# A change to a kernel

A Trainium2 kernel in raw Bass. Each change is traced through the code before it is run; then its result is given, and at the end why.

## The inputs

From the reference program:

~~~python
kernel_name = 'mk_vit_tower_d1_tok_img1024_r4_f1b3a9'
~~~

The reference program's inputs, by name, type and shape:

~~~text
x: float32 [32, 3, 96, 96]
L0_tok_W: float32 [256, 768]
L0_tok_b: float32 [256]
L0_tok_class_token: float32 [1, 1, 256]
L0_tok_pos_embedding: float32 [1, 37, 256]
L0_attn_ln1_w: float32 [256]
L0_attn_ln1_b: float32 [256]
L0_attn_q_w: float32 [256, 256]
L0_attn_q_b: float32 [256]
L0_attn_k_w: float32 [256, 256]
L0_attn_k_b: float32 [256]
L0_attn_v_w: float32 [256, 256]
L0_attn_v_b: float32 [256]
L0_attn_o_w: float32 [256, 256]
L0_attn_o_b: float32 [256]
L0_attn_ln2_w: float32 [256]
L0_attn_ln2_b: float32 [256]
L0_attn_fc_w: float32 [1024, 256]
L0_attn_fc_b: float32 [1024]
L0_attn_proj_w: float32 [256, 1024]
L0_attn_proj_b: float32 [256]
L0_ffn_gate_w: float32 [16, 256]
L0_ffn_Wg: float32 [16, 1024, 256]
L0_ffn_Wu: float32 [16, 1024, 256]
L0_ffn_Wd: float32 [16, 256, 1024]
L0_ffn_Sg: float32 [512, 256]
L0_ffn_Su: float32 [512, 256]
L0_ffn_Sd: float32 [256, 512]
~~~

## The kernel

This version passes the check below. Parts that the changes do not touch are left out, as marked.

~~~python
from contextlib import ExitStack
import numpy as np
import concourse.bass as bass
from concourse import mybir
P = 128
IMAGES, GRID, PATCH_K = 32, 36, 768
SEQ = GRID + 1
T = IMAGES * SEQ
TILES = -(-T // P)
TP = TILES * P
D = 256
# ... lines 12 to 18 stand in the diff
C = int(T * 2.0 / E)
HC = C // 2
SH = 512
SC = SH // P
ROW = D + E
BASE = SEQ + 2
BITS = 30
NOWHERE = 4096.0
PAIRS = MC // 2
WGU = 2 * KC * MLP
# ... lines 29 to 32 left out
K_ID, K_TRI = 0, P
K_CHUNK = 2 * P
K_PART = K_CHUNK + TILES * E
K_LIM = K_PART + TILES * E
K_IOTA = K_LIM + TILES * E
KCOLS = K_IOTA + HC
# ... lines 39 to 44 left out
AX = mybir.AxisListType.X
class Step:
    def __init__(self, i, c):
        self.i, self.c, self.par = i, c, c % 2
# ... lines 49 to 54 left out
    def off(self, k):
        return Step(self.i, self.c + k)
    def times(self, per, plus):
        return self.i * (2 * per) + (self.c * per + plus)
def vit_tower(nc, patches, sel, wtok, base, wqkv, bqkv, wo, bo, wfc, wproj, bproj, cols, gate,
              wsh, wsd, wex, consts, out):
    with ExitStack() as ctx:
        def sb(name, shape, dt=F32):
            return ctx.enter_context(nc.sbuf_tensor(name, shape, dt))
        def sem(name):
            return ctx.enter_context(nc.semaphore(name))
# ... lines 66 to 72 stand in the diff
        kst = sb("kst", [P, KCOLS])
        ident = kst[:, K_ID:K_ID + P]
# ... lines 75 to 89 left out
        wsh_s = sb("wsh_s", [P, KC, 2 * SH])
        wsd_s = sb("wsd_s", [P, SC, D])
# ... lines 92 to 94 left out
        h_all = sb("h_all", [P, TILES, D])
# ... lines 96 to 105 left out
        x2T = sb("x2T", [P, KC, P])
        attnT = sb("attnT", [P, KC, P])
        hidT = sb("hidT", [P, MC, P])
# ... lines 109 to 119 stand in the diff
        mx = sb("mx", [P, TILES])
        score = sb("score", [P, TILES, E])
        sums = sb("sums", [P, TILES])
        cand = sb("cand", [P, E], I32)
        flip = sb("flip", [P, E], I32)
        cmp = sb("cmp", [P, TILES, E], BF16)
        ge = sb("ge", [P, TILES, 2, E], BF16)
        gef = sb("gef", [P, 2, TILES, E])
# ... lines 128 to 136 stand in the diff
        o_init = [sb(f"o_init{b}", [P, D]) for b in range(2)]
        slot_g = [sb(f"slot_g{b}_{k}", [HC, 1], U32) for b in range(2) for k in range(2)]
        slot_s = [sb(f"slot_s{b}_{k}", [HC, 1], U32) for b in range(2) for k in range(2)]
# ... lines 140 to 152 left out
        w_in = {n: sem(f"in_{n}") for n in ("consts", "tok", "qkv", "o", "fc", "proj", "moe")}
# ... lines 154 to 158 left out
        init_out = [sem(f"init_out{b}") for b in range(2)]
        ones_made, casts_made = sem("ones_made"), sem("casts_made")
        tok_done, h_copied = sem("tok_done"), sem("h_copied")
        a_stats, a_rstd, x0_made, xh_made = sem("a_stats"), sem("a_rstd"), sem("x0_made"), sem("xh_made")
# ... lines 163 to 168 stand in the diff
        fc_done, hid_made = sem("fc_done"), sem("hid_made")
        proj_done, hx_made, h2_made = sem("proj_done"), sem("hx_made"), sem("h2_made")
        f_stats, f_rstd, y_made = sem("f_stats"), sem("f_rstd"), sem("y_made")
        y_turned, yT_made = sem("y_turned"), sem("yT_made")
        v_passed, p_passed = sem("v_passed"), sem("p_passed")
        v_chain, p_chain = sem("v_chain"), sem("p_chain")
        logits_done, centred, exps_made, scores_made = sem("logits_done"), sem("centred"), sem("exps_made"), sem("scores_made")
        cmp_made, counted = sem("cmp_made"), sem("counted")
        split_made, prefixed = sem("split_made"), sem("prefixed")
        digits_made, hot_made, slots_done, slots_made = sem("digits_made"), sem("hot_made"), sem("slots_done"), sem("slots_made")
        sgu_done, sgel_made, shid_made = sem("sgu_done"), sem("sgel_made"), sem("shid_made")
        sd_done, init_made = sem("sd_done"), sem("init_made")
        slot_copied = sem("slot_copied")
        row_in = [sem(f"row_in{b}") for b in range(2)]
        x_turned, xgT_made = sem("x_turned"), sem("xgT_made")
        egu_done, egel_made, ehid_made = sem("egu_done"), sem("egel_made"), sem("ehid_made")
# ... lines 185 to 192 stand in the diff
                sp.dma_start(patch_s[s.par][:], patches[s.n]).then_inc(patch_in[s.par], 16)
                sp.dma_start(sel_s[s.par][:], sel[s.n]).then_inc(patch_in[s.par], 16)
            load_patch(Step(0, 0))
            sp.dma_start(wtok_s[:], wtok).then_inc(w_in["tok"], 16)
# ... lines 197 to 203 left out
            def load_gu(s, e):
                sp.dma_start(wex_s[s.par][:, 0:WGU], wex[e, :, 0:WGU]).then_inc(gu_in[s.par], 16)
            def load_dn(s, e):
                sp.dma_start(wex_s[s.par][:, WGU:WEX], wex[e, :, WGU:WEX]).then_inc(dn_in[s.par], 16)
# ... lines 208 to 232 stand in the diff
                sp.wait_ge(init_made, t + 1)
                sp.dma_start(out[t * P:(t + 1) * P, :], o_init[t % 2][:]).then_inc(init_out[t % 2], 16)
            with sp.Fori(0, E // 2 - 1) as i:
                for u in range(2):
# ... lines 237 to 239 left out
                    sp.wait_ge(down_done, s.times(1, 1))
                    load_dn(s, s.n + 2)
        @block.gpsimd
        def _(gp):
# ... lines 244 to 252 stand in the diff
                gp.tensor_scalar(tmp[:, k:k + 1], var, EPS, None, ALU.add).then_inc(p_chain, 1)
                gp.wait_ge(p_chain, base_count(1))
                return gp.tensor_tensor(rstd[:, k:k + 1], tmp[:, k:k + 1], nhalf[:], ALU.pow)
            def norm_c(s, at):
                gp.wait_ge(c_stats, s.times(1, 1))
# ... lines 258 to 263 stand in the diff
                gp.wait_ge(p_chain, at(3))
                gp.tensor_tensor(tmp[:, 5:6], tmp[:, 4:5], mv[:, 0, 1:2], ALU.mult).then_inc(p_chain, 1)
                gp.wait_ge(p_chain, at(4))
                inverse_root(3, tmp[:, 5:6], lambda k: at(4 + k)).then_inc(a_rstd, 1)
            def norm_f(s, at):
                gp.wait_ge(f_stats, s.times(1, 1))
                inverse_root(2, mv[:, 2, 1:2], at).then_inc(f_rstd, 1)
            def sum_hx(s):
# ... lines 272 to 292 stand in the diff
                norm_f(s, lambda k: count + 1 + k)
                count += 2
# ... lines 295 to 328 left out
        def _(act):
# ... lines 330 to 333 left out
            def copy_h(s):
                act.wait_ge(tok_done, s.times(1, 1))
                act.activation(h_all[:, s.n, :], ps_tok[:, 0:D], ACT.Copy).then_inc(h_copied, 1)
            def scale_xh(s):
                act.wait_ge(x0_made, s.times(1, 1))
                act.activation(xh[s.par][:], x_all[:, s.n, :], ACT.Copy, scale=rstd[:, 3:4]).then_inc(xh_made, 1)
# ... lines 340 to 344 left out
            def turn_xn(s):
                act.wait_ge(xh_turned, s.times(1, 1))
                affine(xnT, COL_LN1W, COL_LN1B).then_inc(xnT_made, 1)
            def qkv(s):
# ... lines 349 to 355 stand in the diff
            def turn_attn(s):
                act.wait_ge(attn_turned, s.times(1, 1))
                act.activation(attnT[:].rearrange("p k t -> p (k t)"), ps_tr[:, 0:D], ACT.Copy).then_inc(attnT_made, 1)
            def turn_x2(s):
                act.wait_ge(x2_turned, s.times(1, 1))
                affine(x2T, COL_LN2W, COL_LN2B).then_inc(x2T_made, 1)
            def gelu(s):
                for g in range(2):
                    act.wait_ge(fc_done, s.times(2, g + 1))
                    for k in range(4):
                        m = 4 * g + k
                        last = act.activation(hidT[:, m, :], ps_fc[g][:, k * P:(k + 1) * P], ACT.Gelu,
                                              bias=colc[:, COL_FCB + m:COL_FCB + m + 1])
                    last.then_inc(hid_made, 1)
            def turn_y(s):
                act.wait_ge(y_turned, s.times(1, 1))
                act.activation(yT[:, :, bass.ds(s.n * P, P)], ps_tr[:, 0:D].rearrange("p (k t) -> p k t", k=KC),
                               ACT.Copy).then_inc(yT_made, 1)
# ... lines 374 to 409 stand in the diff
                               ACT.Copy).then_inc(xgT_made, 1)
# ... lines 411 to 418 left out
            def expert(s, first, last):
# ... lines 420 to 435 left out
        def _(ve):
            ve.wait_ge(w_in["consts"], 32)
            ve.tensor_copy(tri_b[:], kst[:, K_TRI:K_TRI + P]).then_inc(casts_made, 1)
            def moments(k, src, at, done):
                ve.sem_inc(v_passed, 1)
                ve.bn_stats(stats[:, k, :], src).then_inc(v_chain, 1)
# ... lines 442 to 471 stand in the diff
            def a_scale(s):
                ve.wait_ge(a_rstd, s.times(1, 1))
                ve.wait_ge(a_stats, s.times(1, 1))
                ve.tensor_scalar(x_all[:, s.n, :], h_all[:, s.n, :], mv[:, 0, 0:1], rstd[:, 0:1],
                                 ALU.subtract, ALU.mult).then_inc(x0_made, 1)
# ... lines 477 to 492 left out
            def f_scale(s, has_older):
                ve.wait_ge(f_rstd, s.times(1, 1))
                ve.wait_ge(f_stats, s.times(1, 1))
                if has_older:
                    ve.wait_ge(y_out[s.par], s.half * 16)
                ve.tensor_scalar(y_s[s.par][:], h_all[:, s.n, :], mv[:, 2, 0:1], rstd[:, 2:3],
                                 ALU.subtract, ALU.mult).then_inc(y_made, 1)
# ... lines 500 to 581 stand in the diff
                chain += 1
                ins.then_inc(v_chain, 1)
                ve.wait_ge(v_chain, chain)
# ... lines 585 to 591 left out
            link(ve.tensor_tensor(score[:], score[:], sums[:].unsqueeze(2).to_broadcast([P, TILES, E]), ALU.mult))
            lim = kst[:, K_LIM:K_LIM + TILES * E].rearrange("p (t e) -> p t e", e=E)
# ... lines 594 to 624 stand in the diff
            link(ve.tensor_tensor(pos[:], pf[:, :, 1, :], cgt[:].unsqueeze(1).to_broadcast([P, TILES, E]), ALU.add))
# ... lines 626 to 632 left out
            for k, col in enumerate((K_CHUNK, K_PART)):
                v = kst[:, col:col + TILES * E].rearrange("p (t e) -> p t e", e=E)
                for b in range(2):
# ... lines 636 to 659 stand in the diff
                ve.wait_ge(egel_made, s.times(PAIRS, p + 1))
                ve.tensor_tensor(hexT[:, 2 * p:2 * p + 2, :].rearrange("p m c -> p (m c)"),
                                 ps_up[p % 2][:, 0:2 * C], gel[p % 2], ALU.mult).then_inc(ehid_made, 1)
# ... lines 663 to 668 left out
            def weigh(s):
# ... lines 670 to 674 left out
                ve.wait_ge(weight_made, s.times(2, 2))
# ... lines 676 to 692 stand in the diff
                expert(Step(i, 3), False, False)
                expert(Step(i, 4), False, False)
# ... lines 695 to 699 left out
        def _(pe):
# ... lines 701 to 704 left out
            def embed(s):
                pe.wait_ge(patch_in[s.par], s.half * 32 + 32)
                if not (isinstance(s.n, int) and s.n == 0):
                    pe.wait_ge(h_copied, s.times(1, 0))
                pe.matmul(ps_tok[:, 0:D], sel_s[s.par][:], base_s[:], start=True, stop=False)
                for k in range(TKC):
                    last = pe.matmul(ps_tok[:, 0:D], patch_s[s.par][:, k, :], wtok_s[:, k, :], start=False, stop=(k == TKC - 1))
                last.then_inc(tok_done, 1)
# ... lines 713 to 746 left out
            def project_mlp(s):
# ... lines 748 to 754 left out
                last.then_inc(proj_done, 1)
# ... lines 756 to 824 stand in the diff
            g = ge[:].rearrange("p t k e -> p (t k e)")
            pe.matmul(ps_prefix[:, 0:TILES * n], tri_b[:], g, start=True, stop=False)
            for t in range(TILES - 1):
                left = TILES - 1 - t
                pe.matmul(ps_prefix[:, (t + 1) * n:TILES * n].rearrange("p (t c) -> p t c", c=n), ones_b[:],
                          g[:, t * n:(t + 1) * n].unsqueeze(1).to_broadcast([P, left, n]),
                          start=False, stop=(t == TILES - 2))
# ... lines 832 to 850 stand in the diff
                pe.wait_ge(row_in[s.par], s.half * 32 + 32)
# ... lines 852 to 856 left out
            def gate_up(s, p):
# ... lines 858 to 862 left out
                for w, dst in ((0, ps_gate), (KC * MLP, ps_up)):
                    for x in range(2):
                        m = 2 * p + x
                        for k in range(KC):
                            lo = w + k * MLP + m * P
# ... lines 868 to 870 left out
            def down(s, p):
# ... lines 872 to 874 left out
                for m in (2 * p, 2 * p + 1):
                    for k in range(KC):
                        lo = WGU + m * D + k * P
# ... lines 878 to 881 left out
            def turn_eo(s):
# ... lines 883 to 910 stand in the diff
            expert(Step(0, E - 1), False, True)
            down(Step(0, E - 1), PAIRS - 1)
            turn_eo(Step(0, E - 1))
def _lay_out(inp):
# ... lines 915 to 924 left out
    sel[np.where(t % SEQ == 0, SEQ + 1, SEQ), t] = 1
    a["sel"] = np.ascontiguousarray(sel.reshape(BASE, TILES, P).transpose(1, 0, 2))
# ... lines 927 to 933 stand in the diff
    a["wo"], a["bo"] = chunks(f["L0_attn_o_w"]), f["L0_attn_o_b"][None]
# ... lines 935 to 968 left out
~~~

## The check

Each version is built for the chip and then run in the instruction-level simulator with its race detector on. The run must end, and the outputs must be finite and agree with the reference within bounds. A version can fail by a data race, a semaphore race, a deadlock, NaN or inf, wrong values, a read of memory that it has not written, or a refusal by the build. The simulator fills memory that was never written with NaN and refuses most reads of bytes that still belong to an earlier tile.

## Change 1, to the kernel above

~~~diff
--- before.py
+++ after.py
@@ -12,7 +12,7 @@
 KC = D // P
 TKC = PATCH_K // P
 H, HD = 16, 16
-HE = HD + 1
+HH = H // 2
 MLP = 1024
 MC = MLP // P
 E = 16
@@ -66,7 +66,10 @@
         bank = [ctx.enter_context(nc.psum_tensor(f"bank{n}", [P, 512], F32)) for n in range(8)]
         ps_tok, ps_tr, ps_qk, ps_v, ps_o = bank[0], bank[1], bank[2], bank[3], bank[4]
         ps_fc, ps_proj = (bank[5], bank[6]), bank[7]
-        ps_logit, ps_count, ps_prefix, ps_slot = bank[0], bank[1], bank[0], bank[1]
+        ps_num = bank[0][:, D:D + HH * HD]
+        ps_logit, ps_count, ps_prefix, ps_slot = bank[0], bank[1], bank[0], bank[1][:, E:5 * E]
+        ps_shared = (bank[2], bank[3], bank[5], bank[6])
+        ps_sd = [bank[b][:, h * D:(h + 1) * D] for b in (4, 7, 5, 6) for h in range(2)]
         ps_gate, ps_up, ps_down = (bank[2], bank[5]), (bank[3], bank[6]), (bank[4], bank[7])
         ps_xt, ps_ot = bank[0], bank[1]
         rows = nc.dram_tensor("token_rows", (TP, ROW), F32).ap()
@@ -109,11 +112,12 @@
         neg = sb("neg", [P, 2 * D])
         expo = sb("expo", [P, 2 * D])
         qk = [sb(f"qk{b}", [P, 2 * D]) for b in range(2)]
-        vx = [sb(f"vx{b}", [P, HE, H]) for b in range(2)]
+        vx = [sb(f"vx{b}", [P, HD, H]) for b in range(2)]
         scratch = sb("scratch", [P, SC * TP])
-        prod = scratch[:, 0:HD * HE * H]
-        kv = sb("kv", [P, HE, HD])
-        num = sb("num", [P, H, HE])
+        prod = [scratch[:, g * HH * D:(g + 1) * HH * D] for g in range(2)]
+        qkt = sb("qkt", [P, H, H])
+        num = sb("num", [P, HH, HD])
+        den = sb("den", [P, H])
         rden = sb("rden", [P, H])
         attn = sb("attn", [P, D])
         yT = sb("yT", [P, KC, TP])
@@ -128,9 +132,10 @@
         pos = sb("pos", [P, TILES, E])
         pos2 = sb("pos2", [P, TILES, E])
         cgt = sb("cgt", [P, E])
-        onehot = sb("onehot", [P, TILES, E // 4, HC], BF16)
+        onehot = [sb(f"onehot{b}", [P, TILES, 2, HC], BF16) for b in range(2)]
         digits = sb("digits", [P, TILES, E, 4], BF16)
         slotf = sb("slotf", [HC, E, 4])
+        warm = sb("warm", [1, 1])
         slot = sb("slot", [HC, E, 2], U32)
         gel_sh = sb("gel_sh", [P, 512])
         hshT = scratch[:].rearrange("p (m t) -> p m t", m=SC)
@@ -163,6 +168,7 @@
         xh_turned, xnT_made = sem("xh_turned"), sem("xnT_made")
         qkv_done, neg_made, exp_made, v_made = sem("qkv_done"), sem("neg_made"), sem("exp_made"), sem("v_made")
         qk_made, attn_made = sem("qk_made"), sem("attn_made")
+        prod_made, num_done = sem("prod_made"), sem("num_done")
         attn_turned, attnT_made, o_done = sem("attn_turned"), sem("attnT_made"), sem("o_done")
         x1_made, c_stats, c_rstd, x2_made = sem("x1_made"), sem("c_stats"), sem("c_rstd"), sem("x2_made")
         x2_turned, x2T_made = sem("x2_turned"), sem("x2T_made")
@@ -185,8 +191,13 @@
         down_done, eoT_made, e_turned, eo_made = sem("down_done"), sem("eoT_made"), sem("e_turned"), sem("eo_made")
         scattered, weight_made = sem("scattered"), sem("weight_made")
         block = ctx.enter_context(nc.Block())
-        SPAN = [(0, 512), (512, 512), (1024, 256)]
-        SHARED = [(lo, n, m) for lo, n in SPAN for m in range(SC)]
+        SPAN = 2 * P
+        SHARED = [(lo, m) for lo in range(0, TP, SPAN) for m in range(SC)]
+        EARLY = 3
+        FILL = [4 * (len(SHARED) - EARLY) * r // BITS for r in range(BITS + 1)]
+        HIDE = {r: [j for j in range(EARLY, len(SHARED))
+                    if min(q for q in range(BITS) if FILL[q + 1] >= 4 * (j - EARLY + 1)) + 2 == r]
+                for r in range(BITS + 2)}
         @block.sync
         def _(sp):
             def load_patch(s):
@@ -208,25 +219,25 @@
             def store_y(s):
                 sp.wait_ge(y_made, s.times(1, 1))
                 sp.dma_start(rows[bass.ds(s.n * P, P), 0:D], y_s[s.par][:]).then_inc(y_out[s.par], 16)
-            def turn(s, first, last):
-                if not last:
-                    sp.wait_ge(tok_done, s.times(1, 1))
-                    load_patch(s.off(2))
-                if not first:
-                    store_y(s.off(-1))
-            turn(Step(0, 0), True, False)
+            def next_patch(s):
+                sp.wait_ge(tok_done, s.times(1, -1))
+                load_patch(s)
+            next_patch(Step(0, 2))
             sp.dma_start(gate_s[:], gate).then_inc(w_in["moe"], 16)
             sp.dma_start(wsh_s[:], wsh).then_inc(w_in["moe"], 16)
             sp.dma_start(wsd_s[:], wsd).then_inc(w_in["moe"], 16)
-            turn(Step(0, 1), False, False)
+            next_patch(Step(0, 3))
+            next_patch(Step(0, 4))
             for e in range(2):
                 load_gu(Step(0, e), e)
                 load_dn(Step(0, e), e)
-            with sp.Fori(0, 3) as i:
-                turn(Step(i, 2), False, False)
-                turn(Step(i, 3), False, False)
-            for c in range(TILES - 2, TILES + 1):
-                turn(Step(0, c), False, True)
+            with sp.Fori(0, 2) as i:
+                for c in (1, 2):
+                    next_patch(Step(i, c + 4))
+                    store_y(Step(i, c - 1))
+            next_patch(Step(0, TILES - 1))
+            for t in range(4, TILES):
+                store_y(Step(0, t))
             sp.wait_ge(scores_made, 1)
             sp.dma_start(rows[:, D:ROW].rearrange("(t p) e -> p t e", p=P), score[:]).then_inc(score_out, 16)
             for t in range(TILES):
@@ -244,9 +255,7 @@
             gp.memset(ones_row[:], 1.0)
             gp.memset(nhalf[:], -0.5)
             gp.memset(ones_b[:], 1.0)
-            for b in range(2):
-                last = gp.memset(vx[b][:], 1.0)
-            last.then_inc(ones_made, 1)
+            gp.memset(warm[:], 0.0).then_inc(ones_made, 1)
             gp.wait_ge(ones_made, 1)
             def inverse_root(k, var, base_count):
                 gp.sem_inc(p_passed, 1)
@@ -258,6 +267,7 @@
                 inverse_root(1, mv[:, 1, 1:2], at).then_inc(c_rstd, 1)
             def norm_a(s, at):
                 gp.wait_ge(a_stats, s.times(1, 1))
+                gp.wait_ge(xh_made, s.times(1, 0))
                 inverse_root(0, mv[:, 0, 1:2], at).then_inc(p_chain, 1)
                 gp.wait_ge(p_chain, at(2))
                 gp.tensor_tensor(tmp[:, 4:5], rstd[:, 0:1], rstd[:, 0:1], ALU.mult).then_inc(p_chain, 1)
@@ -272,21 +282,20 @@
                 gp.wait_ge(x1_made, s.times(1, 1))
                 gp.wait_ge(h2_made, s.times(1, 0))
                 gp.tensor_tensor(hx[:], h_all[:, s.n, :], x_all[:, s.n, :], ALU.add).then_inc(hx_made, 1)
-            norm_a(Step(0, 0), lambda k: k)
-            def turn(s, first):
-                at = lambda k: s.times(7, 3 + k)
-                if not first:
-                    norm_c(s.off(-1), at)
-                    sum_hx(s.off(-1))
-                norm_a(s.off(1), (lambda k: at(1 + k)) if not first else (lambda k: 5 + k))
-                if not first:
-                    norm_f(s.off(-1), lambda k: at(6 + k))
-            turn(Step(0, 0), True)
-            with gp.Fori(0, (TILES - 2) // 2) as i:
-                turn(Step(i, 1), False)
-                turn(Step(i, 2), False)
-            count = 3 + 7 * (TILES - 1)
-            for c in (TILES - 1, TILES):
+            for t in range(3):
+                norm_a(Step(0, t), lambda k, t=t: 5 * t + k)
+            def turn(s):
+                at = lambda k: s.times(7, 8 + k)
+                norm_c(s.off(-1), at)
+                sum_hx(s.off(-1))
+                norm_a(s.off(2), lambda k: at(1 + k))
+                norm_f(s.off(-1), lambda k: at(6 + k))
+            with gp.Fori(0, 3) as i:
+                turn(Step(i, 1))
+                turn(Step(i, 2))
+            turn(Step(0, 7))
+            count = 8 + 7 * 8
+            for c in (TILES - 2, TILES - 1, TILES):
                 s = Step(0, c - 1)
                 norm_c(s, lambda k: count + k)
                 sum_hx(s)
@@ -349,7 +358,7 @@
                 act.wait_ge(qkv_done, s.times(1, 1))
                 act.wait_ge(qk_made, s.times(1, 0))
                 act.activation(neg[:], ps_qk[:], ACT.Relu, scale=-1.0).then_inc(neg_made, 1)
-                act.activation(vx[s.par][:, 0:HD, :].rearrange("p e h -> p (e h)"), ps_v[:, 0:D],
+                act.activation(vx[s.par][:].rearrange("p e h -> p (e h)"), ps_v[:, 0:D],
                                ACT.Copy).then_inc(v_made, 1)
                 act.wait_ge(neg_made, s.times(1, 1))
                 act.activation(expo[:], neg[:], ACT.Exp, scale=-1.0).then_inc(exp_made, 1)
@@ -374,36 +383,52 @@
             act.wait_ge(w_in["consts"], 32)
             copy_h(Step(0, 0))
             scale_xh(Step(0, 0))
+            copy_h(Step(0, 1))
             turn_xn(Step(0, 0))
             act.wait_ge(ones_made, 1)
             qkv(Step(0, 0))
-            def turn(s, first, last):
-                if not first:
+            scale_xh(Step(0, 1))
+            def turn(s, prev, nxt, third):
+                if prev:
                     turn_attn(s.off(-1))
-                if not last:
-                    copy_h(s.off(1))
-                if not first:
+                if nxt:
+                    turn_xn(s.off(1))
+                    qkv(s.off(1))
+                if third:
+                    copy_h(s.off(2))
+                if prev:
                     turn_x2(s.off(-1))
                     gelu(s.off(-1))
-                if not last:
-                    scale_xh(s.off(1))
-                    turn_xn(s.off(1))
-                    qkv(s.off(1))
-                if not first:
+                if third:
+                    scale_xh(s.off(2))
+                if prev:
                     turn_y(s.off(-1))
-            turn(Step(0, 0), True, False)
-            with act.Fori(0, (TILES - 2) // 2) as i:
-                turn(Step(i, 1), False, False)
-                turn(Step(i, 2), False, False)
-            turn(Step(0, TILES - 1), False, True)
-            turn(Step(0, TILES), False, True)
+            def gelu_shared(j):
+                act.wait_ge(sgu_done, j + 1)
+                if j >= 2:
+                    act.wait_ge(shid_made, j - 1)
+                act.activation(gel_sh[:, (j % 2) * SPAN:(j % 2 + 1) * SPAN], ps_shared[j % 4][:, 0:SPAN],
+                               ACT.Gelu).then_inc(sgel_made, 1)
+            turn(Step(0, 0), False, True, True)
+            with act.Fori(0, 3) as i:
+                turn(Step(i, 1), True, True, True)
+                turn(Step(i, 2), True, True, True)
+            turn(Step(0, 7), True, True, True)
+            turn(Step(0, 8), True, True, False)
+            turn(Step(0, 9), True, False, False)
+            s9 = Step(0, TILES - 1)
+            turn_attn(s9)
+            gelu_shared(0)
+            gelu_shared(1)
+            turn_x2(s9)
+            gelu(s9)
+            gelu_shared(2)
+            act.activation(warm[:], warm[:], ACT.Exp)
+            turn_y(s9)
             act.wait_ge(centred, 1)
             act.activation(score[:], score[:], ACT.Exp).then_inc(exps_made, 1)
-            for j, (lo, n, m) in enumerate(SHARED):
-                act.wait_ge(sgu_done, j + 1)
-                if j:
-                    act.wait_ge(shid_made, j)
-                act.activation(gel_sh[:, 0:n], ps_gate[j % 2][:, 0:n], ACT.Gelu).then_inc(sgel_made, 1)
+            for j in range(EARLY, len(SHARED)):
+                gelu_shared(j)
             def turn_x(s):
                 act.wait_ge(x_turned, s.times(1, 1))
                 act.activation(xgT[s.par].rearrange("p k c -> p (k c)"), ps_xt[:, 0:KC * C],
@@ -442,30 +467,33 @@
                 ve.wait_ge(v_chain, at(1))
                 ve.sem_inc(v_passed, 1)
                 ve.bn_aggr(mv[:, k, :], stats[:, k, :]).then_inc(done, 1)
-            def half_kv_product(s, g, at):
-                if g == 0:
-                    ve.wait_ge(v_made, s.times(1, 1))
-                n = HD // 2
-                k = qk[s.par][:, D:2 * D].rearrange("p (d h) -> p d h", h=H)[:, g * n:(g + 1) * n]
-                ve.tensor_tensor(prod4[:, g * n:(g + 1) * n], k.unsqueeze(2).to_broadcast([P, n, HE, H]),
-                                 vx[s.par][:].unsqueeze(1).to_broadcast([P, n, HE, H]), ALU.mult).then_inc(v_chain, 1)
-            def half_kv_sum(s, g, at):
-                n = HD // 2
+            def heads(ap, g):
+                return ap.rearrange("p (h d) -> p h d", d=HD)[:, g * HH:(g + 1) * HH]
+            def qk_product(s, g):
+                q = heads(qk[s.par][:, 0:D], g).unsqueeze(2).to_broadcast([P, HH, H, HD])
+                k = qk[s.par][:, D:2 * D].rearrange("p (j d) -> p j d", d=HD).unsqueeze(1).to_broadcast([P, HH, H, HD])
+                ve.tensor_tensor(prod[g].rearrange("p (h j d) -> p h j d", h=HH, j=H), q, k, ALU.mult).then_inc(v_chain, 1)
+            def qk_sum(s, g, at):
                 ve.wait_ge(v_chain, at)
-                ve.tensor_reduce(kv[:].rearrange("p e d -> p d e")[:, g * n:(g + 1) * n], prod4[:, g * n:(g + 1) * n],
+                ve.tensor_reduce(qkt[:, g * HH:(g + 1) * HH, :], prod[g].rearrange("p (h j d) -> p h j d", h=HH, j=H),
                                  AX, ALU.add).then_inc(v_chain, 1)
-            def half_out_product(s, g, at):
-                n = H // 2
+            def v_product_pe(s, at):
+                ve.wait_ge(v_made, s.times(1, 1))
                 ve.wait_ge(v_chain, at)
-                q = qk[s.par][:, 0:D].rearrange("p (h d) -> p h d", d=HD)[:, g * n:(g + 1) * n]
-                ve.tensor_tensor(prodo[:, g * n:(g + 1) * n], q.unsqueeze(2).to_broadcast([P, n, HE, HD]),
-                                 kv[:].unsqueeze(1).to_broadcast([P, n, HE, HD]), ALU.mult).then_inc(v_chain, 1)
-            def half_out_sum(s, g, at):
-                n = H // 2
+                a = qkt[:, HH:, :].rearrange("p h j -> p j h").unsqueeze(3).to_broadcast([P, H, HH, HD])
+                v = vx[s.par][:].rearrange("p e j -> p j e").unsqueeze(2).to_broadcast([P, H, HH, HD])
+                ve.tensor_tensor(prod[1].rearrange("p (j h e) -> p j h e", j=H, h=HH), a, v, ALU.mult).then_inc(prod_made, 1)
+            def v_product(s, at):
                 ve.wait_ge(v_chain, at)
-                ve.tensor_reduce(num[:, g * n:(g + 1) * n, :], prodo[:, g * n:(g + 1) * n], AX, ALU.add).then_inc(v_chain, 1)
-            prod4 = prod.rearrange("p (d e h) -> p d e h", d=HD, e=HE)
-            prodo = prod.rearrange("p (h e d) -> p h e d", h=H, e=HE)
+                a = qkt[:, 0:HH, :].unsqueeze(2).to_broadcast([P, HH, HD, H])
+                v = vx[s.par][:].unsqueeze(1).to_broadcast([P, HH, HD, H])
+                ve.tensor_tensor(prod[0].rearrange("p (h e j) -> p h e j", h=HH, e=HD), a, v, ALU.mult).then_inc(v_chain, 1)
+            def v_sum(s, at):
+                ve.wait_ge(v_chain, at)
+                ve.tensor_reduce(num[:], prod[0].rearrange("p (h e j) -> p h e j", h=HH, e=HD), AX, ALU.add).then_inc(v_chain, 1)
+            def divide(s, g, src):
+                return ve.tensor_tensor(heads(attn[:], g), src, rden[:, g * HH:(g + 1) * HH].unsqueeze(2).to_broadcast([P, HH, HD]),
+                                        ALU.mult)
             def a_moments(s, at):
                 ve.wait_ge(h_copied, s.times(1, 1))
                 moments(0, h_all[:, s.n, :], at, a_stats)
@@ -500,82 +528,86 @@
             def combine(s):
                 ve.wait_ge(exp_made, s.times(1, 1))
                 ve.scalar_tensor_tensor(qk[s.par][:], ps_qk[:], 0.0, expo[:], ALU.max, ALU.add).then_inc(qk_made, 1)
-            ve.wait_ge(ones_made, 1)
             a_moments(Step(0, 0), lambda k: k)
             a_scale(Step(0, 0))
+            a_moments(Step(0, 1), lambda k: 1 + k)
+            a_scale(Step(0, 1))
             combine(Step(0, 0))
-            CHAIN = 12
-            def turn(s, first, last, attend=True):
-                at0 = 1 if first else None
-                at = (lambda k: 1 + k) if first else (lambda k: s.times(CHAIN, k - 1))
+            CHAIN = 11
+            def turn(s, at, prev, nxt, third):
                 n = 0
-                if attend:
-                    ve.wait_ge(qk_made, s.times(1, 1))
-                    half_kv_product(s, 0, None)
+                def gain():
+                    nonlocal n
                     n += 1
-                    p0 = n
-                if not first:
+                    return at(n)
+                ve.wait_ge(qk_made, s.times(1, 1))
+                qk_product(s, 1)
+                product1 = gain()
+                qk_product(s, 0)
+                product0 = gain()
+                if prev:
                     c_moments(s.off(-1), lambda k, n=n: at(n + k))
-                    n += 1
-                if attend:
-                    half_kv_product(s, 1, None)
-                    n += 1
-                    p1 = n
-                if not first:
+                    gain()
+                qk_sum(s, 1, product1)
+                sum1 = gain()
+                if prev:
                     c_scale(s.off(-1))
-                if attend:
-                    half_kv_sum(s, 0, at(p0))
-                    n += 1
-                if not last:
-                    a_moments(s.off(1), lambda k, n=n: at(n + k))
-                    n += 1
-                if attend:
-                    half_kv_sum(s, 1, at(p1))
-                    n += 1
-                    k1 = n
-                if not last:
-                    a_scale(s.off(1))
-                if attend:
-                    half_out_product(s, 0, at(k1))
-                    n += 1
-                    o0 = n
-                    half_out_product(s, 1, at(k1))
-                    n += 1
-                    o1 = n
-                if not first:
+                qk_sum(s, 0, product0)
+                sum0 = gain()
+                v_product_pe(s, sum1)
+                if third:
+                    a_moments(s.off(2), lambda k, n=n: at(n + k))
+                    gain()
+                ve.wait_ge(v_chain, sum0)
+                ve.tensor_reduce(den[:], qkt[:], AX, ALU.add).then_inc(v_chain, 1)
+                summed = gain()
+                if nxt:
+                    combine(s.off(1))
+                if third:
+                    a_scale(s.off(2))
+                v_product(s, sum0)
+                product0 = gain()
+                ve.wait_ge(v_chain, summed)
+                ve.reciprocal(rden[:], den[:]).then_inc(v_chain, 1)
+                gain()
+                if prev:
                     f_moments(s.off(-1), lambda k, n=n: at(n + k))
-                    n += 1
-                if attend:
-                    half_out_sum(s, 0, at(o0))
-                    n += 1
-                if not first:
-                    f_scale(s.off(-1), True if not isinstance(s.n, int) else s.n >= 3)
-                if attend:
-                    half_out_sum(s, 1, at(o1))
-                    n += 1
-                    ve.wait_ge(v_chain, at(n))
-                    ve.reciprocal(rden[:], num[:, :, HD]).then_inc(v_chain, 1)
-                    n += 1
-                    ve.wait_ge(v_chain, at(n))
-                    ve.tensor_tensor(attn[:].rearrange("p (h e) -> p h e", h=H), num[:, :, 0:HD],
-                                     rden[:].unsqueeze(2).to_broadcast([P, H, HD]), ALU.mult).then_inc(attn_made, 1)
-                if not last:
-                    combine(s.off(1))
+                    gain()
+                v_sum(s, product0)
+                done = gain()
+                if prev:
+                    f_scale(s.off(-1), not isinstance(s.n, int) or s.n >= 3)
+                ve.wait_ge(v_chain, done)
+                divide(s, 0, num[:])
+                ve.wait_ge(num_done, s.times(1, 1))
+                divide(s, 1, ps_num.rearrange("p (h e) -> p h e", e=HD)).then_inc(attn_made, 1)
                 return n
-            n0 = turn(Step(0, 0), True, False)
-            assert n0 == 10
-            turn(Step(0, 1), False, False)
-            turn(Step(0, 2), False, False)
-            with ve.Fori(0, 3) as i:
-                turn(Step(i, 3), False, False)
-                turn(Step(i, 4), False, False)
-            turn(Step(0, TILES - 1), False, True)
-            chain = CHAIN * (TILES - 1) - 1 + 11
+            chain = 2
+            chain += turn(Step(0, 0), lambda k: 2 + k, False, True, True)
+            assert chain == CHAIN
+            at = lambda s: lambda k: s.times(CHAIN, k)
+            for c in (1, 2):
+                turn(Step(0, c), at(Step(0, c)), True, True, True)
+            with ve.Fori(0, 2) as i:
+                for c in (3, 4):
+                    turn(Step(i, c), at(Step(i, c)), True, True, True)
+            turn(Step(0, 7), at(Step(0, 7)), True, True, True)
+            chain = CHAIN * 8
+            chain += turn(Step(0, 8), lambda k: CHAIN * 8 + k, True, True, False)
+            chain += turn(Step(0, 9), lambda k, c=chain: c + k, True, False, False)
+            def shared_hidden(j):
+                lo, m = SHARED[j]
+                ve.wait_ge(sgel_made, j + 1)
+                ve.tensor_tensor(hshT[:, m, lo:lo + SPAN], ps_shared[j % 4][:, SPAN:2 * SPAN],
+                                 gel_sh[:, (j % 2) * SPAN:(j % 2 + 1) * SPAN], ALU.mult).then_inc(shid_made, 1)
             s9 = Step(0, TILES - 1)
             c_moments(s9, lambda k: chain + k)
             c_scale(s9)
+            shared_hidden(0)
+            shared_hidden(1)
             f_moments(s9, lambda k: chain + 1 + k)
             f_scale(s9, True)
+            shared_hidden(2)
             chain += 2
             def link(ins):
                 nonlocal chain
@@ -594,31 +626,30 @@
             ve.tensor_tensor(score[:], score[:], lim, ALU.min).then_inc(scores_made, 1)
             link(ve.memset(cand[:], 1 << (BITS - 1)))
             ve.wait_ge(scores_made, 1)
-            def shared_hidden(j):
-                lo, n, m = SHARED[j]
-                ve.wait_ge(sgel_made, j + 1)
-                ve.tensor_tensor(hshT[:, m, lo:lo + n], ps_up[j % 2][:, 0:n], gel_sh[:, 0:n], ALU.mult).then_inc(shid_made, 1)
             def shared_out(t):
-                ve.wait_ge(sd_done, t + 1)
+                ve.wait_ge(sd_done, (t | 1) + 1)
                 if t >= 2:
                     ve.wait_ge(init_out[t % 2], 16 * (t // 2))
-                ve.tensor_tensor(o_init[t % 2][:], ps_down[t % 2][:, 0:D], h_all[:, t, :], ALU.add).then_inc(init_made, 1)
+                ve.tensor_tensor(o_init[t % 2][:], ps_sd[t % 8], h_all[:, t, :], ALU.add).then_inc(init_made, 1)
             thr = cand[:].bitcast(F32)
             for r in range(BITS):
                 bit = BITS - 1 - r
                 ve.tensor_tensor(cmp[:], score[:], thr.unsqueeze(1).to_broadcast([P, TILES, E]), ALU.is_ge)\
                   .then_inc(cmp_made, 1)
+                for j in HIDE[r]:
+                    shared_hidden(j)
                 ve.wait_ge(counted, r + 1)
                 link(ve.tensor_scalar(flip[:], ps_count[:, 0:E], C - 0.5, float(1 << bit), ALU.is_lt, ALU.mult))
                 if bit:
-                    link(ve.tensor_scalar(flip[:], flip[:], 1 << (bit - 1), None, ALU.bitwise_or))
-                link(ve.tensor_tensor(cand[:], cand[:], flip[:], ALU.bitwise_xor))
-                if r >= 2 and (r - 2) % 2 == 0 and (r - 2) // 2 < len(SHARED):
-                    shared_hidden((r - 2) // 2)
+                    link(ve.scalar_tensor_tensor(cand[:], flip[:], 1 << (bit - 1), cand[:], ALU.bitwise_or, ALU.bitwise_xor))
+                else:
+                    link(ve.tensor_tensor(cand[:], cand[:], flip[:], ALU.bitwise_xor))
             tb = thr.unsqueeze(1).to_broadcast([P, TILES, E])
             for k, op in enumerate((ALU.is_gt, ALU.is_equal)):
                 ve.tensor_tensor(ge[:, :, k, :], score[:], tb, op).then_inc(split_made, 1)
                 ve.tensor_tensor(gef[:, k, :, :], score[:], tb, op)
+            for j in HIDE[BITS] + HIDE[BITS + 1]:
+                shared_hidden(j)
             ve.wait_ge(prefixed, 1)
             pf = ps_prefix[:, 0:TILES * 2 * E].rearrange("p (t k e) -> p t k e", k=2, e=E)
             link(ve.tensor_copy(cgt[:], ps_count[:, 0:E]))
@@ -636,24 +667,29 @@
                     last = ve.tensor_tensor(digits[:, :, :, 2 * k + b], gef[:, b], v, ALU.mult)
             last.then_inc(digits_made, 1)
             link(ve.scalar_tensor_tensor(flat(pos[:]), flat(gef[:, 1]), -float(HC), flat(pos[:]), ALU.mult, ALU.add))
-            iota = kst[:, K_IOTA:K_IOTA + HC].unsqueeze(1).unsqueeze(1).to_broadcast([P, TILES, E // 4, HC])
-            for q in range(4):
-                if q:
-                    ve.wait_ge(slots_done, q)
-                a = pos[:, :, 4 * q:4 * q + 4].unsqueeze(3).to_broadcast([P, TILES, E // 4, HC])
-                ve.tensor_tensor(onehot[:], a, iota, ALU.is_equal).then_inc(hot_made, 1)
-                if q == 0:
-                    shared_out(0)
-                if q < 3:
-                    shared_out(q + 1)
-            ve.wait_ge(slots_done, 4)
-            link(ve.tensor_copy(slotf[:].rearrange("p e k -> p (e k)"), ps_slot[0:HC, 0:4 * E]))
-            link(ve.scalar_tensor_tensor(slot[:], slotf[:, :, 0:2], float(P), slotf[:, :, 2:4], ALU.mult, ALU.add))
+            iota = kst[:, K_IOTA:K_IOTA + HC].unsqueeze(1).unsqueeze(1).to_broadcast([P, TILES, 2, HC])
+            def hot(q):
+                if q >= 2:
+                    ve.wait_ge(slots_done, q - 1)
+                a = pos[:, :, 2 * q:2 * q + 2].unsqueeze(3).to_broadcast([P, TILES, 2, HC])
+                ve.tensor_tensor(onehot[q % 2][:], a, iota, ALU.is_equal).then_inc(hot_made, 1)
+            def tokens(q):
+                ve.wait_ge(slots_done, q + 1)
+                f = slotf[:, 2 * q:2 * q + 2, :]
+                ve.tensor_copy(f.rearrange("p e k -> p (e k)"), ps_slot[0:HC, 8 * q:8 * q + 8]).then_inc(slots_made, 1)
+                ve.wait_ge(slots_made, q + 1)
+                link(ve.scalar_tensor_tensor(slot[:, 2 * q:2 * q + 2, :], f[:, :, 0:2], float(P), f[:, :, 2:4], ALU.mult, ALU.add))
             def copy_slot(s):
                 for k in range(2):
                     ve.tensor_copy(slot_g[2 * s.par + k][:], slot[:, s.n, k:k + 1]).then_inc(slot_copied, 1)
+            hot(0)
+            hot(1)
+            tokens(0)
             copy_slot(Step(0, 0))
             copy_slot(Step(0, 1))
+            for t in range(4):
+                shared_out(t)
+            tokens(1)
             for t in range(4, TILES):
                 shared_out(t)
             def hidden(s, p):
@@ -676,17 +712,29 @@
                 for k in range(2):
                     ve.tensor_scalar(eo[2 * s.par + k], ps_ot[0:HC, k * D:(k + 1) * D],
                                      weight[2 * s.par + k][:], None, ALU.mult).then_inc(eo_made, 1)
-            def expert(s, first, last):
+            def expert(s, first, last, hots=()):
                 take_weight(s)
                 hidden(s, 0)
+                for q in hots[0:2]:
+                    hot(q)
                 hidden(s, 1)
                 if not first:
                     weigh(s.off(-1))
+                for q in hots[0:2]:
+                    tokens(q)
+                for q in hots[2:4]:
+                    hot(q)
                 hidden(s, 2)
                 if not last:
                     copy_slot(s.off(2))
+                for q in hots[2:4]:
+                    tokens(q)
+                for q in hots[4:6]:
+                    hot(q)
                 hidden(s, 3)
-            expert(Step(0, 0), True, False)
+                for q in hots[4:6]:
+                    tokens(q)
+            expert(Step(0, 0), True, False, range(2, E // 2))
             expert(Step(0, 1), False, False)
             expert(Step(0, 2), False, False)
             with ve.Fori(0, E // 2 - 3) as i:
@@ -756,69 +804,90 @@
             def turn_y(s):
                 pe.wait_ge(y_made, s.times(1, 1))
                 turn_two(y_s[s.par], y_turned)
+            def sum_values(s):
+                pe.wait_ge(prod_made, s.times(1, 1))
+                pe.wait_ge(h_copied, TILES if isinstance(s.n, int) and s.n > TILES - 3 else s.times(1, 3))
+                n = HH * HD
+                for j in range(H):
+                    last = pe.matmul(ps_num, ident, prod[1][:, j * n:(j + 1) * n], start=(j == 0), stop=(j == H - 1))
+                last.then_inc(num_done, 1)
             pe.wait_ge(w_in["tok"], 32)
             embed(Step(0, 0))
+            embed(Step(0, 1))
             pe.wait_ge(w_in["consts"], 32)
             pe.wait_ge(ones_made, 1)
             pe.wait_ge(w_in["qkv"], 32)
             project_qkv(Step(0, 0))
-            def turn(s, first, last):
-                if not first:
+            def turn(s, prev, nxt, third):
+                if prev:
                     project_attn(s.off(-1))
-                if not last:
-                    embed(s.off(1))
-                if not first:
+                if nxt:
+                    project_qkv(s.off(1))
+                if third:
+                    embed(s.off(2))
+                if prev:
                     mlp(s.off(-1))
                     project_mlp(s.off(-1))
-                if not last:
-                    project_qkv(s.off(1))
-                if not first:
+                sum_values(s)
+                if prev:
                     turn_y(s.off(-1))
-            turn(Step(0, 0), True, False)
+            turn(Step(0, 0), False, True, True)
             pe.wait_ge(w_in["o"], 32)
             pe.wait_ge(w_in["fc"], 16)
             pe.wait_ge(w_in["proj"], 32)
-            turn(Step(0, 1), False, False)
-            turn(Step(0, 2), False, False)
             with pe.Fori(0, 3) as i:
-                turn(Step(i, 3), False, False)
-                turn(Step(i, 4), False, False)
-            turn(Step(0, TILES - 1), False, True)
-            turn(Step(0, TILES), False, True)
-            pe.wait_ge(w_in["moe"], 48)
-            pe.wait_ge(yT_made, TILES)
-            pe.wait_ge(h_copied, TILES)
-            for t in range(TILES):
+                turn(Step(i, 1), True, True, True)
+                turn(Step(i, 2), True, True, True)
+            turn(Step(0, 7), True, True, True)
+            turn(Step(0, 8), True, True, False)
+            turn(Step(0, 9), True, False, False)
+            def shared_gate_up(j):
+                lo, m = SHARED[j]
+                if j >= 4:
+                    pe.wait_ge(shid_made, j - 3)
+                for x in range(2):
+                    for k in range(KC):
+                        last = pe.matmul(ps_shared[j % 4][:, x * SPAN:(x + 1) * SPAN],
+                                         wsh_s[:, k, x * SH + m * P:x * SH + (m + 1) * P], yT[:, k, lo:lo + SPAN],
+                                         start=(k == 0), stop=(k == KC - 1))
+                        if x == 1 and k == KC - 1:
+                            last.then_inc(sgu_done, 1)
+                        yield
+            def logits(t):
                 for k in range(KC):
                     last = pe.matmul(ps_logit[:, t * E:(t + 1) * E], yT[:, k, t * P:(t + 1) * P], gate_s[:, k, :],
                                      start=(k == 0), stop=(k == KC - 1))
-            last.then_inc(logits_done, 1)
-            def shared_gate_up(j):
-                lo, n, m = SHARED[j]
-                if j >= 2:
-                    pe.wait_ge(shid_made, j - 1)
-                for w, dst in ((0, ps_gate), (SH, ps_up)):
-                    for k in range(KC):
-                        last = pe.matmul(dst[j % 2][:, 0:n], wsh_s[:, k, w + m * P:w + (m + 1) * P], yT[:, k, lo:lo + n],
-                                         start=(k == 0), stop=(k == KC - 1))
-                        yield
-                last.then_inc(sgu_done, 1)
+                return last
+            s9 = Step(0, TILES - 1)
+            project_attn(s9)
+            pe.wait_ge(w_in["moe"], 48)
+            for j in range(2):
+                for _ in shared_gate_up(j):
+                    pass
+            mlp(s9)
+            project_mlp(s9)
+            for _ in shared_gate_up(2):
+                pass
+            for t in range(TILES - 1):
+                logits(t)
+            turn_y(s9)
+            pe.wait_ge(yT_made, TILES)
+            logits(TILES - 1).then_inc(logits_done, 1)
             def shared_down(t):
-                if t >= 2:
-                    pe.wait_ge(init_made, t - 1)
+                if t >= 8:
+                    pe.wait_ge(init_made, 2)
                 for m in range(SC):
-                    last = pe.matmul(ps_down[t % 2][:, 0:D], hshT[:, m, t * P:(t + 1) * P], wsd_s[:, m, :],
+                    last = pe.matmul(ps_sd[t % 8], hshT[:, m, t * P:(t + 1) * P], wsd_s[:, m, :],
                                      start=(m == 0), stop=(m == SC - 1))
                 last.then_inc(sd_done, 1)
-            pe.wait_ge(h2_made, TILES)
+            filler = (step for j in range(EARLY, len(SHARED)) for step in shared_gate_up(j))
             for r in range(BITS):
                 pe.wait_ge(cmp_made, r + 1)
                 for t in range(TILES):
                     last = pe.matmul(ps_count[:, 0:E], ones_b[:], cmp[:, t, :], start=(t == 0), stop=(t == TILES - 1))
                 last.then_inc(counted, 1)
-                if r % 2 == 0 and r // 2 < len(SHARED):
-                    for _ in shared_gate_up(r // 2):
-                        pass
+                for _ in range(FILL[r + 1] - FILL[r]):
+                    next(filler)
             pe.wait_ge(split_made, 2)
             pe.wait_ge(casts_made, 1)
             n = 2 * E
@@ -832,19 +901,22 @@
             for t in range(TILES):
                 last = pe.matmul(ps_count[:, 0:E], ones_b[:], ge[:, t, 0, :], start=(t == 0), stop=(t == TILES - 1))
             last.then_inc(prefixed, 1)
-            shared_down(0)
-            shared_down(1)
-            pe.wait_ge(digits_made, 1)
-            for q in range(4):
+            def slots(q):
                 pe.wait_ge(hot_made, q + 1)
-                for x in range(E // 4):
-                    e = E // 4 * q + x
+                if q:
+                    pe.wait_ge(slots_made, q)
+                for e in (2 * q, 2 * q + 1):
                     for t in range(TILES):
-                        last = pe.matmul(ps_slot[0:HC, 4 * e:4 * e + 4], onehot[:, t, x, :], digits[:, t, e, :],
+                        last = pe.matmul(ps_slot[0:HC, 4 * e:4 * e + 4], onehot[q % 2][:, t, e % 2, :], digits[:, t, e, :],
                                          start=(t == 0), stop=(t == TILES - 1))
                 last.then_inc(slots_done, 1)
-                if q < 3:
-                    shared_down(2 + q)
+            pe.wait_ge(shid_made, len(SHARED))
+            for t in range(4):
+                shared_down(t)
+            pe.wait_ge(digits_made, 1)
+            slots(0)
+            shared_down(4)
+            slots(1)
             for t in range(5, TILES):
                 shared_down(t)
             def turn_x(s):
@@ -883,28 +955,34 @@
                 pe.wait_ge(eoT_made, s.times(1, 1))
                 if not (isinstance(s.n, int) and s.n == 0):
                     pe.wait_ge(eo_made, s.times(2, 0))
+                pe.wait_ge(slots_made, E // 2)
                 for b in range(2):
                     for k in range(KC):
                         last = pe.transpose(ps_ot[0:HC, b * D + k * P:b * D + (k + 1) * P], eoT[:, k, b * HC:(b + 1) * HC], ident)
                 last.then_inc(e_turned, 1)
-            def expert(s, first, last):
+            def expert(s, first, last, hots=()):
                 gate_up(s, 0)
                 if not first:
                     down(s.off(-1), PAIRS - 1)
                 gate_up(s, 1)
                 if not first:
                     turn_eo(s.off(-1))
+                for q in hots[0:2]:
+                    slots(q)
                 down(s, 0)
                 gate_up(s, 2)
                 if not last:
                     turn_x(s.off(1))
+                for q in hots[2:4]:
+                    slots(q)
                 down(s, 1)
                 gate_up(s, 3)
+                for q in hots[4:6]:
+                    slots(q)
                 down(s, 2)
             turn_x(Step(0, 0))
             pe.wait_ge(init_made, TILES)
-            pe.wait_ge(shid_made, len(SHARED))
-            expert(Step(0, 0), True, False)
+            expert(Step(0, 0), True, False, range(2, E // 2))
             with pe.Fori(0, E // 2 - 1) as i:
                 expert(Step(i, 1), False, False)
                 expert(Step(i, 2), False, False)
@@ -927,7 +1005,7 @@
     a["wtok"] = chunks(f["L0_tok_W"])
     a["base"] = np.concatenate([f["L0_tok_pos_embedding"][0], f["L0_tok_b"][None], f["L0_tok_class_token"][0]])
     turned = np.arange(D).reshape(H, HD).T.reshape(-1)
-    order = [np.arange(D), turned, turned]
+    order = [np.arange(D), np.arange(D), turned]
     ws = [f["L0_attn_%s_w" % n][o] for n, o in zip("qkv", order)]
     bs = [f["L0_attn_%s_b" % n][o] for n, o in zip("qkv", order)]
     a["wqkv"], a["bqkv"] = chunks(np.concatenate(ws)), np.concatenate(bs)[None]
~~~

### Trace

1. Hunks in order.
- `HE` gives way to `HH`=8. Sizes: T=1184, TILES=10, TP=1280, C=148, HC=74, SC=4.
- PSUM: `ps_num` is bank 0 columns 256:384, `ps_slot` is bank 1 columns 16:80, `ps_shared` is banks 2,3,5,6, and `ps_sd` is half-banks of 4,7,5,6.
- SBUF: `vx`, two `prod` halves, `qkt`, `num`, `den`, two `onehot` buffers, `warm`.
- Semaphores `prod_made`, `num_done`; `slots_made` gains a use. `SPAN` and `SHARED` are redefined; `EARLY`, `FILL`, `HIDE` are new.
- Sync: patch and y order. GpSimd: norm_a runs two tiles ahead, the `vx` memset goes.
- ScalarE: turn order, `gelu_shared`, a warm Exp. VectorE: new attention, chain counts, fused bit flip, hots and tokens.
- PE: `sum_values`, interleaved shared matmuls, slots split over expert 0. Host: k is no longer turned.

2. Space and shapes. `prod` takes 2*2048=4096 of scratch's 5120 floats. The onehot total stays 5920 bytes. `qkt`, `den` and `warm` add less than `kv`, `num` and `vx` give back, so the footprint shrinks.

3. Is the arithmetic the same? Old: kv[e,d]=sum_j k v, then q·kv. New: qkt[h,j]=sum_d q k, then sum_j qkt v. The denominator is sum_j qkt[h,j], as the ones column gave. k is read as `(j d)`, matching `order = [.., np.arange(D), turned]`; v is `p e j`, still turned. `prod[1]` is laid `(j h e)`, and PE adds sixteen 128-column slices through `ident`. The algebra agrees.

4. Vector chain. Before turn 0: two bn_stats, count 2. Turn 0 adds 9 (two products, two sums, a_moments, den, v_product, reciprocal, v_sum), making 11=`CHAIN`. Turn 1: c_moments is third (at 2+1), a_moments sixth, f_moments tenth, v_sum eleventh. Turn 5 is i=1,c=3: 22+33=55=5*11. Turns 8 and 9 lack a_moments and add 10 each: 88, 98, 108. Every wait equals its producer.

5. GpSimd chain. norm_a adds 5, so three make 15. `at = s.times(7, 8 + k)` at c=1 gives 15+k; norm_c 1, norm_a 5, norm_f 1 make 7. Seven turns give 64, and `count = 8 + 7 * 8`=64. norm_a(s+2) overwrites `rstd[:,0]` and `rstd[:,3]`; `gp.wait_ge(xh_made, s.times(1, 0))` puts it after both readers of the previous tile.

6. Start order. ScalarE: copy_h(0), scale_xh(0), copy_h(1), turn_xn(0), qkv(0), scale_xh(1). PE: embed(0), embed(1) waiting h_copied 1, project_qkv(0). a_scale(1) needs norm_a(1), which needs xh_made 1, already given. No cycle.

7. Middle turn s. PE: project_attn(s-1), project_qkv(s+1), embed(s+2), mlp(s-1), project_mlp(s-1), sum_values(s), turn_y(s-1). Vector's c_scale(s-1) precedes its combine(s+1), whose exp needs only project_qkv, ahead of mlp in PE order. a_moments(s+2) needs copy_h(s+2), before the blocking turn_x2 in ScalarE order. It proceeds.

8. Can qkv(s+1) overwrite `vx` under v_product(s-1)? qk_made alone would allow it, since combine(s) precedes v_product(s-1). ScalarE runs turn_attn(s-1) first, and attn_turned follows attn_made(s-1). Ordered.

9. Bank 0. Does sum_values meet ScalarE's copy_h? It waits h_copied s+3, the count after copy_h(s+2); for s=8,9 it waits 10. Does embed(s+3) meet `divide` reading `ps_num`? Project_attn(s) precedes that embed and needs the attention result; its wait is in left-out lines, but attn's transpose depends on it. `prod[1]` is rewritten only after vector waited num_done of the previous tile, and v_product_pe waits sum1.

10. The ps_tr guards in lines 713-746 are left out. The new order keeps a consumer wait between users: attnT before project_o, xnT before qkv, x2T before fc. The y-to-attn succession existed already.

11. Sync. next_patch(n) waits tok_done n-1, so embed(n-2) is done. The loop loads 5,6,7,8 and stores 0..3; then 9 is loaded and 4..9 stored. f_scale waits y_out from tile 2 on. Turn_y(s-1) precedes sum_values(s+1), so `y_s` reuse also follows the PE reads.

12. Tail. Shared j=0,1 go to banks 2,3 after project_attn(9), when combine(9) and v_made are past. yT through tile 8 was made before attnT(9) in ScalarE order. j=2 uses bank 5 after project_mlp consumed the hidden values. hshT overlays `prod`, but its writes follow num_done and v_sum on vector. The removed `h2_made` wait is covered: turn_y(9) needs y_made(9), later than h2.

13. Filler. SHARED has 20 entries; 17 remain, 68 steps. FILL = 0,2,4,6,9,... and FILL[30]=68, so `next` runs exactly 68 times and the last increment precedes its yield. j=3 ends in round q=1, hidden in round 3. j=7 starts in round 7 and waits shid_made 4, met in round 3. j=19 ends in q=29, so HIDE[31], handled after the search. gel_sh slots are kept by `shid_made, j - 1`.

14. Bit step: `(flip | 1<<(bit-1)) ^ cand` equals the old pair. Operands are int32 in SBUF, and the Trainium skill says bit-vector immediates are raw 32-bit patterns (page "DVE: scalar operands, raw-bit mode, write accounting and state across instructions"). Whether this builder encodes the integer immediate of `scalar_tensor_tensor` so is not printed; some risk remains.

15. shared_down. Tiles 0,1 share bank 4, and shared_out waits `(t | 1) + 1`, so no half is read while its neighbour is written. Tile 8 waits init_made 2. Banks 5,6 are free through `pe.wait_ge(shid_made, len(SHARED))`.

16. Slots. The Trainium skill ("PSUM — Partial Sum Buffer") makes an error of any two-engine access to one bank and quadrant at once. In expert 0, PE slots(3) waits tokens(2), which follows hidden(0,1), served by gate_up(1) already issued. slots(5) needs tokens(4), after hidden(0,2) and gate_up(2). slots(7) needs tokens(6), after hidden(0,3) and gate_up(3). No cycle. turn_eo waits slots_made 8=2+6.

17. copy_slot(2) needs slot rows from tokens(1), done before expert 0. Later copies use rows finished by the end of expert 0. The aliases behind `gel`, `eo` and `xgT` are left out; nothing printed puts them over `pos` or `digits`, now live longer.

18. Weighing. No fault is found. The riskiest new access is `ps_num` in the bank of `ps_tok`; the h_copied wait in `sum_values` closes it on one side, and the attn dependency before embed on the other. Left-out aliases and the fused bit operation keep some doubt. The forecast is a pass.

Verdict before the run: it passes the check (chance of passing: 80 in 100).

### Result

The version passed the check.

## Why change 1 passed

A near version failed with a data race:

~~~text
PsumBankConflict: PSUM bank conflict (core 0): PE WRITE(bank1) and the earlier DVE READ(bank1) both use PSUM bank 1, partitions 0-31, and nothing orders them: the earlier instruction is DVE instruction #410 and engine PE is only synchronized with DVE instructions through #408.
Prior Instruction I-1886 : DVE TensorCopy wait:S[slots_done]>=8 out=[dt.float32@slotf_set+56:[[64, 74], [1, 8]]] in=[dt.float32@bank1_set+72:[[512, 74], [1, 8]]]  update:S[slots_made]++1
[cut]
~~~

From that version to this one:

~~~diff
--- before.py
+++ after.py
@@ -956,4 +956,5 @@
                 if not (isinstance(s.n, int) and s.n == 0):
                     pe.wait_ge(eo_made, s.times(2, 0))
+                pe.wait_ge(slots_made, E // 2)
                 for b in range(2):
                     for k in range(KC):
~~~

The tightest place is bank 1. `ps_slot` is `bank[1][:, E:5 * E]` and `ps_ot` is `bank[1]`. The change moves slots and tokens 2 to 7 into expert 0, so VectorE's last slot read comes close to the first `pe.transpose(ps_ot[0:HC, ...` in `turn_eo(Step(0, 0))`. The `eo_made` wait in `turn_eo` asks only for 0 when `s.n` is 0, so it proves nothing there, and `eoT_made` does not cover VectorE's last read.

`pe.wait_ge(slots_made, E // 2)` orders them: 8 is reached only when the copy in `tokens(7)` has completed.

The near version lacks just that line. Its message names a PE write of bank 1 against an earlier VectorE copy with `wait:S[slots_done]>=8`, output offset 56 = 8*7 and input offset 72 = 16+56, which is `tokens(7)`. PE was ordered only through #408, likely the `tokens(6)` copy that `slots(7)` waits for through `slots_made` 7. The message does not print the PE instruction; it is likely the first transpose of `turn_eo(Step(0, 0))`.

The rule is in the message and in the Trainium skill's "PSUM — Partial Sum Buffer": two engines must not use one bank and quadrant at once, whatever the columns. By that page the near version would be a real hazard on a chip; not run there.

The trace in hindsight. The forecast was right. Step 16 decided it: it gave the bank rule, the `slots_made` waits and "turn_eo waits slots_made 8=2+6". It never said that `turn_eo` writes bank 1, nor that this wait protects the `tokens(7)` read, and step 18 ranked `ps_num` as riskiest instead. Step 10 and the alias part of step 17 rested on left-out lines, and the attn side of step 9 partly did. The pass settles, for the simulator, step 14's doubt about the fused bit operation and the alias doubt; neither is settled for the chip.

To carry over. When reads of a PSUM bank are moved later, into a loop's peeled first trip, find every other user of that whole bank and check that its first write waits for the last moved read, especially where its usual wait is skipped or asks only for 0 on trip 0.
